# Issue order of the row-tiled, column-tiled attention score and shifted-score matmuls on the tensor engine

A Trainium2 kernel in raw Bass, reviewed for correctness before it was run.

## The reference

~~~python
import numpy as np
import jax
import jax.numpy as jnp
def _softmax(x, axis=-1):
    return jax.nn.softmax(x, axis=axis)
def _gelu(x):
    return jax.nn.gelu(x, approximate=True)
def _silu(x):
    return jax.nn.silu(x)
def _sigmoid(x):
    return jax.nn.sigmoid(x)
def _layernorm(x, axis=-1, eps=1e-05):
    m = jnp.mean(x, axis=axis, keepdims=True)
    v = jnp.var(x, axis=axis, keepdims=True)
    return (x - m) / jnp.sqrt(v + eps)
def _scatter_add(tgt, idx, src, axis=0):
    return tgt.at[idx].add(src)
def _segment_sum(src, seg, n):
    return jax.ops.segment_sum(src, seg, n)
kernel_name = 'mk_decoder_preln_d1_seqx_r8_d65315'
def setup_inputs(seed: int=0):
    np.random.seed(seed)
    _w = jnp.asarray
    def _rec_inputs():
        import jax
        import jax.numpy as jnp
        _rk = jax.random.key(seed)
        x = -0.0003929 + 0.9999 * jax.random.normal(jax.random.fold_in(_rk, 1), (16, 64, 128), jnp.float32)
        _lenS = 64 - jax.random.randint(jax.random.fold_in(_rk, 7), (16,), 0, max(1, 64 // 4) + 1, jnp.int32)
        _lenS2 = 64 - jax.random.randint(jax.random.fold_in(_rk, 8), (16,), 0, max(1, 64 // 4) + 1, jnp.int32)
        _ctx_1024P = jax.random.normal(jax.random.fold_in(_rk, 11), (16, 16, 128), jnp.float32)
        _ctx_1024c = jax.random.dirichlet(jax.random.fold_in(_rk, 511), 0.3 * jnp.ones((16,), jnp.float32), (16, 64))
        _ctx_1024t = jnp.einsum('bsk,bkd->bsd', _ctx_1024c, _ctx_1024P)
        _ctx_1024t = _ctx_1024t * jax.lax.rsqrt(jnp.mean(jnp.square(_ctx_1024t)) + 1e-12) * 0.953939
        ctx_1024 = 2.81802e-05 + 1.00001 * (_ctx_1024t + 0.3 * jax.random.normal(jax.random.fold_in(_rk, 611), (16, 64, 128), jnp.float32))
        return (x, ctx_1024)
    x, ctx_1024 = _rec_inputs()
    def _L0_attn_setup():
        import math
        import jax, jax.numpy as jnp
        import numpy as np
        HEADS = 16
        key = jax.random.key(seed)
        k1, k2, k3, k4, k5 = jax.random.split(key, 5)
        B, S, D = (2, 256, 128)
        return {'x': jax.random.normal(k1, (B, S, D), dtype=jnp.float32), 'Wqkv': jax.random.normal(k2, (3 * D, D), dtype=jnp.float32) * (1.0 / math.sqrt(D)), 'bqkv': jax.random.normal(k3, (3 * D,), dtype=jnp.float32) * 0.02, 'Wo': jax.random.normal(k4, (D, D), dtype=jnp.float32) * (1.0 / math.sqrt(D)), 'bo': jax.random.normal(k5, (D,), dtype=jnp.float32) * 0.02}
    _L0_attn_all = _L0_attn_setup()
    _L0_attn_in = {k: v for k, v in _L0_attn_all.items() if k in ('Wqkv', 'bqkv', 'Wo', 'bo')}
    del _L0_attn_all
    def _L0_xattn_setup():
        import jax, jax.numpy as jnp
        import numpy as np
        import math
        D_MODEL = 128
        N_HEADS = 16
        C = 1
        B, L = (8, 256)
        def _glorot(key, fan):
            lim = np.sqrt(6.0 / (fan + fan)).astype(np.float32)
            return jax.random.uniform(key, (fan, fan), jnp.float32, -lim, lim)
        key = jax.random.key(seed)
        ks = jax.random.split(key, 7)
        queries = jax.random.normal(ks[0], (B, L, D_MODEL), jnp.float32)
        keys = jax.random.normal(ks[1], (B, L, D_MODEL), jnp.float32)
        values = jax.random.normal(ks[2], (B, L, D_MODEL), jnp.float32)
        wq = _glorot(ks[3], D_MODEL)
        wk = _glorot(ks[4], D_MODEL)
        wv = _glorot(ks[5], D_MODEL)
        wo = _glorot(ks[6], D_MODEL)
        return {'queries': queries, 'keys': keys, 'values': values, 'wq': wq, 'wk': wk, 'wv': wv, 'wo': wo}
    _L0_xattn_all = _L0_xattn_setup()
    _L0_xattn_in = {k: v for k, v in _L0_xattn_all.items() if k in ('wq', 'wk', 'wv', 'wo')}
    del _L0_xattn_all
    def _L0_ffn_setup():
        import jax, jax.numpy as jnp
        import numpy as np
        DIM = 128
        NUM_EXPERTS = 8
        TOP_K = 2
        HIDDEN = 4 * DIM // TOP_K
        BS, SLEN = (1, 256)
        def _moe(x, gate_w, w_up, w_down, expert_bias):
            bs, slen, dim = x.shape
            xf = x.reshape(-1, dim)
            scores = jax.nn.sigmoid(xf @ gate_w.T)
            biased = scores + expert_bias
            _, sel = jax.lax.top_k(biased, TOP_K)
            top_scores = jnp.take_along_axis(scores, sel, axis=-1)
            def body(acc, ew):
                e, wu, wd = ew
                w_t = jnp.sum(jnp.where(sel == e, top_scores, 0.0), axis=-1)
                xe = xf * w_t[:, None]
                h = jnp.square(jax.nn.relu(xe @ wu.T))
                return (acc + h @ wd.T, None)
            out0 = jnp.zeros_like(xf)
            out, _ = jax.lax.scan(body, out0, (jnp.arange(NUM_EXPERTS), w_up, w_down))
            return out.reshape(bs, slen, dim)
        key = jax.random.key(seed)
        k0, k1, k2, k3 = jax.random.split(key, 4)
        x = jax.random.normal(k0, (BS, SLEN, DIM), dtype=jnp.float32)
        gate_w = jax.random.normal(k1, (NUM_EXPERTS, DIM), dtype=jnp.float32) * 0.02
        w_up = jax.random.normal(k2, (NUM_EXPERTS, HIDDEN, DIM), dtype=jnp.float32) * 0.02
        w_down = jax.random.normal(k3, (NUM_EXPERTS, DIM, HIDDEN), dtype=jnp.float32) * 0.02
        expert_bias = jnp.zeros((NUM_EXPERTS,), dtype=jnp.float32)
        return {'x': x, 'gate_w': gate_w, 'w_up': w_up, 'w_down': w_down, 'expert_bias': expert_bias}
    _L0_ffn_all = _L0_ffn_setup()
    _L0_ffn_in = {k: v for k, v in _L0_ffn_all.items() if k in ('gate_w', 'w_up', 'w_down', 'expert_bias')}
    del _L0_ffn_all
    return {'x': x, 'ctx_1024': ctx_1024, 'L0_attn_Wqkv': _L0_attn_in['Wqkv'], 'L0_attn_bqkv': _L0_attn_in['bqkv'], 'L0_attn_Wo': _L0_attn_in['Wo'], 'L0_attn_bo': _L0_attn_in['bo'], 'L0_xattn_wq': _L0_xattn_in['wq'], 'L0_xattn_wk': _L0_xattn_in['wk'], 'L0_xattn_wv': _L0_xattn_in['wv'], 'L0_xattn_wo': _L0_xattn_in['wo'], 'L0_ffn_gate_w': _L0_ffn_in['gate_w'], 'L0_ffn_w_up': _L0_ffn_in['w_up'], 'L0_ffn_w_down': _L0_ffn_in['w_down'], 'L0_ffn_expert_bias': _L0_ffn_in['expert_bias']}
def reference(x, ctx_1024, L0_attn_Wqkv, L0_attn_bqkv, L0_attn_Wo, L0_attn_bo, L0_xattn_wq, L0_xattn_wk, L0_xattn_wv, L0_xattn_wo, L0_ffn_gate_w, L0_ffn_w_up, L0_ffn_w_down, L0_ffn_expert_bias):
    import jax
    import jax.numpy as jnp
    def _L0_attn_ref(x, Wqkv, bqkv, Wo, bo):
        import math
        import jax, jax.numpy as jnp
        import numpy as np
        HEADS = 16
        B, S, D = x.shape
        H = HEADS
        hd = D // H
        qkv = x @ Wqkv.T + bqkv
        qkv = qkv.reshape(B, H, S, 3 * hd)
        q, k, v = jnp.split(qkv, 3, axis=-1)
        scores = jnp.einsum('bhsd,bhtd->bhst', q, k) * (1.0 / math.sqrt(hd))
        attn = jax.nn.softmax(scores, axis=-1)
        vals = jnp.einsum('bhst,bhtd->bhsd', attn, v)
        vals = vals.reshape(B, S, D)
        return vals @ Wo.T + bo
    def _L0_xattn_ref(queries, keys, values, wq, wk, wv, wo):
        import jax, jax.numpy as jnp
        import numpy as np
        import math
        D_MODEL = 128
        N_HEADS = 16
        C = 1
        B, L = (8, 256)
        def _glorot(key, fan):
            lim = np.sqrt(6.0 / (fan + fan)).astype(np.float32)
            return jax.random.uniform(key, (fan, fan), jnp.float32, -lim, lim)
        Bv, Lv, _ = queries.shape
        H = N_HEADS
        Dh = D_MODEL // N_HEADS
        Q = (queries @ wq).reshape(Bv, Lv, H, Dh).transpose(0, 2, 3, 1)
        K = (keys @ wk).reshape(Bv, Lv, H, Dh).transpose(0, 2, 3, 1)
        V = (values @ wv).reshape(Bv, Lv, H, Dh).transpose(0, 2, 3, 1)
        corr = jnp.fft.irfft(jnp.fft.rfft(Q, axis=-1) * jnp.conj(jnp.fft.rfft(K, axis=-1)), n=Lv, axis=-1)
        k_top = int(math.floor(C * math.log(Lv)))
        top_vals, top_idx = jax.lax.top_k(corr, k_top)
        w = jax.nn.softmax(top_vals, axis=-1)
        t = jnp.arange(Dh)
        out = jnp.zeros_like(V)
        for i in range(k_top):
            gather_idx = (t[None, None, :] - top_idx[..., i]) % Dh
            rolled = jnp.take_along_axis(V, gather_idx[..., None], axis=2)
            out = out + w[..., i, None] * rolled
        out = out.transpose(0, 2, 1, 3).reshape(Bv, Lv, D_MODEL)
        return out @ wo
    def _L0_ffn_ref(x, gate_w, w_up, w_down, expert_bias):
        import jax, jax.numpy as jnp
        import numpy as np
        DIM = 128
        NUM_EXPERTS = 8
        TOP_K = 2
        HIDDEN = 4 * DIM // TOP_K
        BS, SLEN = (1, 256)
        def _moe(x, gate_w, w_up, w_down, expert_bias):
            bs, slen, dim = x.shape
            xf = x.reshape(-1, dim)
            scores = jax.nn.sigmoid(xf @ gate_w.T)
            biased = scores + expert_bias
            _, sel = jax.lax.top_k(biased, TOP_K)
            top_scores = jnp.take_along_axis(scores, sel, axis=-1)
            def body(acc, ew):
                e, wu, wd = ew
                w_t = jnp.sum(jnp.where(sel == e, top_scores, 0.0), axis=-1)
                xe = xf * w_t[:, None]
                h = jnp.square(jax.nn.relu(xe @ wu.T))
                return (acc + h @ wd.T, None)
            out0 = jnp.zeros_like(xf)
            out, _ = jax.lax.scan(body, out0, (jnp.arange(NUM_EXPERTS), w_up, w_down))
            return out.reshape(bs, slen, dim)
        return _moe(x, gate_w, w_up, w_down, expert_bias)
    x = x + _L0_attn_ref(_layernorm(x, axis=-1), L0_attn_Wqkv, L0_attn_bqkv, L0_attn_Wo, L0_attn_bo)
    x = x + _L0_xattn_ref(_layernorm(x, axis=-1), ctx_1024, ctx_1024, L0_xattn_wq, L0_xattn_wk, L0_xattn_wv, L0_xattn_wo)
    x = x + _L0_ffn_ref(_layernorm(x, axis=-1), L0_ffn_gate_w, L0_ffn_w_up, L0_ffn_w_down, L0_ffn_expert_bias)
    return x
_drawn_inputs = setup_inputs
def setup_inputs(seed=0):
    import zlib
    import numpy as np
    out = dict(_drawn_inputs(seed))
    spreads = {'L0_ffn_expert_bias': (0.0, 0.8)}
    factors = {'L0_attn_bqkv': 2.886,
     'L0_attn_bo': 3.578,
     'L0_ffn_gate_w': 8.0,
     'L0_ffn_w_up': 8.0,
     'L0_ffn_w_down': 8.0}
    for name, (base, spread) in spreads.items():
        noise = np.random.default_rng([zlib.crc32(name.encode()), seed]).standard_normal(out[name].shape)
        drawn = base * np.exp(spread * noise) if base else spread * noise
        out[name] = jnp.asarray(drawn.astype(out[name].dtype))
    for name, factor in factors.items():
        out[name] = (out[name] * factor).astype(out[name].dtype)
    return out
~~~

## The kernel before

This version passed the check below.

Parts that the change does not touch are left out, as marked.

~~~python
from contextlib import ExitStack
import concourse.bass as bass
from concourse import mybir
ALU = mybir.AluOpType
ACT = mybir.ActivationFunctionType
F32 = mybir.dt.float32
BF16 = mybir.dt.bfloat16
U32 = mybir.dt.uint32
AX = mybir.AxisListType
P = 128
D = 128
B, L = 16, 64
TILES = B * L // P
CHUNKS = TILES // 2
J, HD = 16, 8
QUAD = 4
GROUPS = 8
S = 64
NB = 4
NF = 32
TOP = 4
EXPERTS, HIDDEN = 8, 256
EPS = 1e-5
SCALE = float(HD) ** -0.5
W_K, W_V, W_O2, W_Q, W_O, W_GATE = 0, 128, 256, 384, 512, 640
R_BQKV, R_BO, R_EBIAS, R_LEN = 0, 384, 512, 520
C_ID = 0
C_FWD = 128
C_INV = 256
C_REL = C_INV + 3 * NB * L
C_HEAD = C_REL + 8
C_IOTA = C_HEAD + J
C_POW = C_IOTA + 8
C_LEN = C_POW + 2
# ... lines 35 to 54 left out
STEPS = steps()
# ... lines 56 to 61 left out
def decoder_layer(nc, x, ctxt, w_qkv, w_mid, w_up, w_down, rows, consts, sel, idb, out):
    with ExitStack() as ctx:
        def sb(name, shape, dt=F32):
            return ctx.enter_context(nc.sbuf_tensor(name, shape, dt))
        def sem(name):
            return ctx.enter_context(nc.semaphore(name))
# ... lines 68 to 84 left out
        nat = sb("nat", [P, 2, 3, J, 32])
        bd = sb("bd", [P, 3, CHUNKS * GROUPS, 2 * S])
        negm = sb("negm", [P, CHUNKS, QUAD, GROUPS])
        negmT = sb("negmT", [32, CHUNKS, 2 * S])
        prob = sb("prob", [P, 2, QUAD, GROUPS, S])
        vbd = sb("vbd", [P, 2, GROUPS, P])
        onat = sb("onat", [P, 2, J, 32])
        rden = sb("rden", [P, 2, J, 2])
# ... lines 93 to 110 left out
        mixT = sb("mixT", [P, NB, D])
        ovT = sb("ovT", [P, 2, NB, HD, J // 2])
        xn3T = sb("xn3T", [P, TILES * P])
        eg = sb("eg", [P, CHUNKS, 2, EXPERTS])
# ... lines 115 to 129 left out
        ps = ctx.enter_context(nc.psum_tensor("ps", [P, 8, 512], F32))
        score_ps = [ps[:, 0, :], ps[:, 1, :]]
        shift_ps = [ps[:, 2, :], ps[:, 3, :]]
        work_ps = [ps[:, 4, :], ps[:, 7, :]]
        turn_ps = ps[:, 5, :]
# ... lines 135 to 185 left out
        def _(sp):
# ... lines 187 to 193 left out
            for name, a in STEPS:
                if name == "mt":
                    sp.wait_ge(turn_free, turn_at[("mt", a, 0)] + 1)
                    for r in range(QUAD):
                        sp.dma_start(bd[32 * r + HD:32 * r + HD + 1, 0, GROUPS * a:GROUPS * (a + 1), :],
                                     negmT[GROUPS * r:GROUPS * (r + 1), a, :]).then_inc(max_row[a], 16)
            for hf in range(2):
                sp.wait_ge(fin_ready, hf + 1)
# ... lines 202 to 204 left out
        def _(pool):
            nc.gpsimd.memset(nat[:], 0.0).then_inc(zeroed, 1)
            pool.wait_ge(zeroed, 1)
            nc.gpsimd.memset(nat[:, :, 1, :, HD:HD + 1], 1.0).then_inc(zeroed, 1)
            for t in range(2):
                nc.gpsimd.memset(nat[:, t, 2, :, 2 * HD + t:2 * HD + t + 1], 1.0).then_inc(zeroed, 1)
            def rsqrt(n):
                pool.wait_ge(stats_ready, 2 * (n + 1))
# ... lines 213 to 238 left out
        def _(act):
# ... lines 240 to 252 left out
            for name, a in STEPS:
# ... lines 254 to 271 left out
                if name == "shift":
                    for r in range(QUAD):
                        act.wait_ge(shift_full, 2 * a + r // 2 + 1)
                        if a >= 2:
                            act.wait_ge(work_full, work_at[("pv", a - 2, 0)] + 1)
                        nc.scalar.activation(prob[:, a % 2, r], shift_ps[r % 2].rearrange("p (h s) -> p h s", s=S), ACT.Exp,
                                             scale=SCALE).then_inc(shift_free, 1)
                if name == "vt2":
# ... lines 280 to 293 left out
                if name == "ov":
                    if a >= 2:
                        act.wait_ge(work_full, work_at[("y2", a - 2, 0)] + 1)
                    turn(name, a, ovT[:, a % 2].rearrange("p b d h -> p b h d"),
                         turn_ps[:, 0:NB * L].rearrange("p (b h d) -> p b h d", b=NB, d=HD))
                if name == "xt3":
                    turn(name, a, xn3T[:, 2 * P * a:2 * P * (a + 1)], turn_ps[:, 0:2 * P])
# ... lines 301 to 320 left out
        def _(dve):
# ... lines 322 to 350 left out
            for name, a in STEPS:
# ... lines 352 to 356 left out
                if name == "qkv":
# ... lines 358 to 360 left out
                    for t in range(2):
                        if a > 0:
                            dve.wait_ge(bd_ready, 6 * (a - 1) + 3 * (t + 1))
                        bias = row_sb[:, R_BQKV:R_BQKV + 3 * D].rearrange("p (c d) -> p c d", d=HD)
                        proj = work(name, a, t)[:, 0:3 * D].rearrange("p (c d) -> p c d", d=HD)
                        nc.vector.tensor_tensor(nat[:, t, 0:2, :, 0:HD].rearrange("p c j d -> p (c j) d"),
                                                proj[:, 0:2 * J], bias[:, 0:2 * J], ALU.add).then_inc(nat_ready, 1)
                        nc.vector.tensor_tensor(nat[:, t, 2, :, HD * t:HD * (t + 1)],
                                                proj[:, 2 * J:3 * J], bias[:, 2 * J:3 * J], ALU.add).then_inc(work_free, 1)
                        dve.wait_ge(nat_ready, 2 * a + t + 1)
                        dve.wait_ge(work_free, work_at[(name, a, t)] + 1)
                        for c in range(3):
                            nc.vector.transpose(
                                bd[:, c, GROUPS * a:GROUPS * (a + 1), S * t:S * (t + 1)].rearrange("p h (j r) -> p j h r", j=J),
                                nat[:, t, c, :, :]).then_inc(bd_ready, 1)
                if name == "score":
                    for r in range(QUAD):
                        dve.wait_ge(score_full, 2 * a + r // 2 + 1)
                        nc.vector.tensor_reduce(negm[:, a, r, :], score_ps[r % 2].rearrange("p (h s) -> p h s", s=S), AX.X, ALU.max,
                                                negate=True).then_inc(score_free, 1)
                if name == "pv":
                    nc.vector.transpose(onat[:, a % 2], work(name, a).rearrange("p (h j r) -> p j h r", h=GROUPS, j=J)).then_inc(work_free, 1)
                    dve.wait_ge(work_free, work_at[(name, a, 0)] + 1)
                    nc.vector.reciprocal(rden[:, a % 2], onat[:, a % 2, :, 2 * HD:2 * HD + 2]).then_inc(rden_ready, 1)
                    dve.wait_ge(rden_ready, a + 1)
                    if a >= 2:
                        dve.wait_ge(turn_full, turn_at[("vt2", a - 2, 0)] + 1)
                    for g in range(2):
                        nc.vector.tensor_tensor(
                            vals[:, a % 2, g].rearrange("p (j d) -> p j d", d=HD), onat[:, a % 2, :, HD * g:HD * (g + 1)],
                            rden[:, a % 2, :, g:g + 1].broadcast_to([P, J, HD]), ALU.mult).then_inc(vals_ready, 1)
                if name == "wo":
                    if a == 0:
                        dve.wait_ge(xb_ready, 1)
                    both = x1[:, 2 * a:2 * a + 2, :]
                    nc.vector.tensor_tensor(both, work(name, a)[:, 0:2 * D].rearrange("p (t n) -> p t n", n=D), both,
                                            ALU.add).then_inc(work_free, 1)
                    dve.wait_ge(work_free, work_at[(name, a, 0)] + 1)
                if name == "dft":
                    stats(norms, x1, a)
                    normalise(norms, xn[:, 1], x1, a)
                    norms += 1
                if name == "qp":
                    if a >= 2:
                        dve.wait_ge(work_full, work_at[("corr", a - 2, 0)] + 1)
                    dve.wait_ge(side_free, side_at[("cproj", a, 0)] + 1)
                    spec = work(name, a)
                    nc.vector.tensor_tensor(prod[:, a % 2, 0:2, :], spec[:, 0:2 * D].rearrange("p (i c) -> p i c", c=D),
                                            kv[:, a, 0:2 * D].rearrange("p (i c) -> p i c", c=D), ALU.mult).then_inc(prod_ready, 1)
                    nc.vector.tensor_tensor(prod[:, a % 2, 3, :], spec[:, 0:D], kv[:, a, D:2 * D], ALU.mult).then_inc(prodc_ready, 1)
                    nc.vector.tensor_tensor(prod[:, a % 2, 2, :], spec[:, D:2 * D], kv[:, a, 0:D], ALU.mult).then_inc(work_free, 1)
                    dve.wait_ge(prodc_ready, 2 * a + 1)
                    dve.wait_ge(work_free, work_at[(name, a, 0)] + 1)
                    nc.vector.tensor_tensor(prod[:, a % 2, 2, :], prod[:, a % 2, 2, :], prod[:, a % 2, 3, :],
                                            ALU.subtract).then_inc(prodc_ready, 1)
                if name == "corr":
                    corr = work(name, a)[:, 0:NB * L].rearrange("p (b s) -> p b s", s=L)
                    for b in range(NB):
                        nc.vector.max(topv[:, a, b, :], corr[:, b, :]).then_inc(top_val, 1)
                    for b in range(NB):
                        dve.wait_ge(top_val, NB * a + b + 1)
                        last = nc.vector.max_index(topi[:, a, b, :], topv[:, a, b, :], corr[:, b, :])
                    last.then_inc(work_free, 1)
                    dve.wait_ge(work_free, work_at[(name, a, 0)] + 1)
                    nc.vector.tensor_tensor(dif[:, a], topv[:, a, :, 0:TOP], topv[:, a, :, 0:1].broadcast_to([P, NB, TOP]),
                                            ALU.subtract).then_inc(dif_ready, 1)
                    link(nc.vector.tensor_single_scalar(topr[:, a], topi[:, a], HD - 1, ALU.bitwise_and))
                    if a == 0:
                        dve.wait_ge(ld_con, 16)
                    for b in range(NB):
                        last = nc.vector.tensor_tensor(
                            hit[:, a, b], topr[:, a, b, 0:TOP].unsqueeze(1).broadcast_to([P, 8, TOP]),
                            con[:, C_REL:C_REL + 8].unsqueeze(2).broadcast_to([P, 8, TOP]), ALU.is_equal)
                        if b < NB - 1:
                            link(last)
                    link(last)
                    dve.wait_ge(ex_ready, a + 1)
                    link(nc.vector.tensor_reduce(exs[:, a], ex[:, a], AX.X, ALU.add))
                    link(nc.vector.reciprocal(exr[:, a], exs[:, a]))
                    link(nc.vector.tensor_tensor(wgt[:, a], ex[:, a], exr[:, a].unsqueeze(2).broadcast_to([P, NB, TOP]), ALU.mult))
                    link(nc.vector.tensor_tensor(hitw[:, a], hit[:, a], wgt[:, a].unsqueeze(2).broadcast_to([P, NB, 8, TOP]), ALU.mult))
                    nc.vector.tensor_reduce(w8[:, a], hitw[:, a], AX.X, ALU.add).then_inc(w8_ready, 1)
                if name == "y2":
                    dve.wait_ge(work_free, work_at[("wo", a, 0)] + 1)
                    nc.vector.tensor_tensor(x2[:, 2 * a:2 * a + 2, :], work(name, a)[:, 0:2 * D].rearrange("p (t n) -> p t n", n=D),
                                            x1[:, 2 * a:2 * a + 2, :], ALU.add).then_inc(work_free, 1)
                    dve.wait_ge(work_free, work_at[(name, a, 0)] + 1)
                if name == "xt3":
                    stats(norms, x2, a)
                    dve.wait_ge(turn_full, turn_at[("xt", a, 0)] + 1)
                    normalise(norms, xn[:, 0], x2, a)
                    norms += 1
                if name == "gate":
                    dve.wait_ge(turn_free, turn_at[(name, a, 0)] + 1)
                    link(nc.vector.tensor_scalar(eg1[:, a], eg[:, a], 1.0, None, ALU.add))
                    link(nc.vector.reciprocal(gate[:, a], eg1[:, a]))
                    link(nc.vector.tensor_tensor(biased[:, a], gate[:, a],
                                                 row_sb[:, R_EBIAS:R_EBIAS + EXPERTS].unsqueeze(1).broadcast_to([P, 2, EXPERTS]), ALU.add))
                    for t in range(2):
                        link(nc.vector.max(bestv[:, a, t], biased[:, a, t]))
                        link(nc.vector.max_index(besti[:, a, t], bestv[:, a, t], biased[:, a, t]))
                    for t in range(2):
                        link(nc.vector.tensor_tensor(pick[:, a, t], besti[:, a, t, 0:2].unsqueeze(1).broadcast_to([P, EXPERTS, 2]),
                                                     con[:, C_IOTA:C_IOTA + 8].unsqueeze(2).broadcast_to([P, EXPERTS, 2]), ALU.is_equal))
                    link(nc.vector.tensor_reduce(picked[:, a], pick[:, a], AX.X, ALU.add))
                    link(nc.vector.tensor_tensor(wtok[:, a], picked[:, a], gate[:, a], ALU.mult))
                    part = [wsplit[:, a, :, EXPERTS * i:EXPERTS * (i + 1)] for i in range(3)]
                    link(nc.vector.tensor_copy(part[0], wtok[:, a]))
                    link(nc.vector.tensor_tensor(rest[:, a, 0], wtok[:, a], part[0], ALU.subtract))
                    link(nc.vector.tensor_copy(part[1], rest[:, a, 0]))
                    link(nc.vector.tensor_tensor(rest[:, a, 1], rest[:, a, 0], part[1], ALU.subtract))
                    nc.vector.tensor_copy(part[2], rest[:, a, 1]).then_inc(split_ready, 1)
                if name == "moe":
                    if a == 0:
                        expert_input(0)
                    if a + 1 < 2 * EXPERTS:
                        expert_input(a + 1)
                    if a < 2 * EXPERTS:
                        for c in range(2):
                            k = 2 * a + c
                            dve.wait_ge(z_free, k + 1)
                            if a >= 2:
                                dve.wait_ge(down_done, a - 1)
                            nc.vector.tensor_tensor(hid[:, k % 4, :], rel[:, k % 2, :], rel[:, k % 2, :], ALU.mult).then_inc(hid_ready, 1)
                    if a in (EXPERTS + 1, 2 * EXPERTS):
                        hf = a // (2 * EXPERTS)
                        dve.wait_ge(work_full, n_work + hf + 1)
                        nc.vector.tensor_tensor(fin[:, 4 * hf:4 * hf + 4, :],
                                                work_ps[(n_work + hf) % 2].rearrange("p (t n) -> p t n", n=D),
                                                x2[:, 4 * hf:4 * hf + 4, :], ALU.add).then_inc(fin_ready, 1)
        @block.tensor
        def _(pe):
            def bank(name, a, part=0):
                use = work_at[(name, a, part)]
                if use >= 2:
                    pe.wait_ge(work_free, use - 1)
                return work_ps[use % 2]
            def turn_bank(name, a):
                use = turn_at[(name, a, 0)]
                if use:
                    pe.wait_ge(turn_free, use)
                return turn_ps
            def side_bank(name, a, part):
                use = side_at[(name, a, part)]
                if use:
                    pe.wait_ge(side_free, use)
                return side_ps
            def turned(name, a):
                pe.wait_ge(turn_free, turn_at[(name, a, 0)] + 1)
            mm = nc.tensor.matmul
            norms = 0
            def broadcast(i):
                hf, e = divmod(i, EXPERTS)
                if i == 0:
                    pe.wait_ge(ld_sel, 32)
                    pe.wait_ge(shift_free, QUAD * CHUNKS)
                if i:
                    pe.wait_ge(wb_free, i)
                turned("wt", 2 * hf + 1)
                mm(wb_ps, selb[:, e, :], wT[:, 4 * P * hf:4 * P * (hf + 1)], start=True, stop=True).then_inc(wb_full, 1)
            for name, a in STEPS:
                if name in ("xt", "dft", "xt3"):
                    norms += 1
                if name in ("xt", "xt3"):
                    if name == "xt" and a == 0:
                        pe.wait_ge(ld_id, 16)
                    pe.wait_ge(norm_ready, 2 * norms)
                    ps_t = turn_bank(name, a)
                    for t in range(2):
                        last = nc.tensor.transpose(ps_t[:, P * t:P * (t + 1)], xn[:, 0, 2 * a + t, :], ident)
                    last.then_inc(turn_full, 1)
                if name == "qkv":
                    if a == 0:
                        pe.wait_ge(ld_wqkv, 16)
                    turned("xt", a)
                    for t in range(2):
                        mm(bank(name, a, t)[:, 0:3 * D], xt[:, a % 2, P * t:P * (t + 1)], wqkv_sb[:], start=True,
                           stop=True).then_inc(work_full, 1)
                if name == "cdft":
                    if a == 0:
                        pe.wait_ge(ld_c, 16)
                        pe.wait_ge(ld_con, 16)
                    ps_t = turn_bank(name, a)
                    spec = ps_t[:, 0:2 * P].rearrange("p (i t f) -> p i t f", i=2, t=2)
                    for t in range(2):
                        mm(spec[:, :, t, :], c_sb[:, 2 * a + t, :], con[:, C_FWD:C_FWD + 2 * 2 * NF].rearrange("p (i f) -> p i f", i=2),
                           start=True, stop=True)
                        last = nc.tensor.transpose(ps_t[:, 2 * P + P * t:2 * P + P * (t + 1)], c_sb[:, 2 * a + t, :], ident)
                    last.then_inc(turn_full, 1)
                if name == "cproj":
                    if a == 0:
                        pe.wait_ge(ld_mid, 16)
                    turned("cdft", a)
                    ps_s = side_bank(name, a, 0)
                    for i in range(2):
                        mm(ps_s[:, D * i:D * (i + 1)], cx[:, a % 2, P * i:P * (i + 1)], wmid_sb[:, W_K:W_K + D], start=True, stop=True)
                    mm(ps_s[:, 2 * P:4 * P], wmid_sb[:, W_V:W_V + D], cx[:, a % 2, 2 * P:4 * P], start=True,
                       stop=True).then_inc(side_full, 1)
                if name == "score":
                    pe.wait_ge(bd_ready, 6 * (a + 1))
                    for pair in range(2):
                        n = 2 * a + pair
                        if n:
                            pe.wait_ge(score_free, 2 * n)
                        for h in range(GROUPS):
                            for i in range(2):
                                q = 32 * (2 * pair + i)
                                for g in range(2):
                                    cols = slice(S * g, S * (g + 1))
                                    last = mm(score_ps[i][cols, S * h:S * (h + 1)], bd[q:q + HD, 0, GROUPS * a + h, cols],
                                              bd[q:q + HD, 1, GROUPS * a + h, cols], start=True, stop=True)
                        last.then_inc(score_full, 1)
                if name == "mt":
                    pe.wait_ge(score_free, QUAD * (a + 1))
                    ps_t = turn_bank(name, a)
                    nc.tensor.transpose(ps_t[0:32, 0:P], negm[:, a].rearrange("p r h -> p (r h)"), ident).then_inc(turn_full, 1)
                if name == "shift":
                    pe.wait_ge(max_row[a], 16 * QUAD)
                    for pair in range(2):
                        n = 2 * a + pair
                        if n:
                            pe.wait_ge(shift_free, 2 * n)
                        for h in range(GROUPS):
                            for i in range(2):
                                q = 32 * (2 * pair + i)
                                for g in range(2):
                                    cols = slice(S * g, S * (g + 1))
                                    last = mm(shift_ps[i][cols, S * h:S * (h + 1)], bd[q:q + HD + 1, 1, GROUPS * a + h, cols],
                                              bd[q:q + HD + 1, 0, GROUPS * a + h, cols], start=True, stop=True)
                        last.then_inc(shift_full, 1)
                if name == "vtr":
                    pe.wait_ge(bd_ready, 6 * (a + 1))
                    for half in range(2):
                        ps_s = side_bank(name, a, half)
                        for h in range(4):
                            last = nc.tensor.transpose(ps_s[:, P * h:P * (h + 1)], bd[:, 2, GROUPS * a + 4 * half + h, :], ident)
                        last.then_inc(side_full, 1)
                if name == "pv":
                    pe.wait_ge(side_free, side_at[("vtr", a, 1)] + 1)
                    o_ps = bank(name, a)
                    for r in range(QUAD):
                        pe.wait_ge(shift_free, QUAD * a + r + 1)
                        for h in range(GROUPS):
                            last = mm(o_ps[32 * r:32 * r + 32, S * h:S * (h + 1)], vbd[:, a % 2, h, 32 * r:32 * r + 32],
                                      prob[:, a % 2, r, h, :], start=True, stop=True)
                    last.then_inc(work_full, 1)
                if name == "vt2":
                    pe.wait_ge(vals_ready, 2 * (a + 1))
                    ps_t = turn_bank(name, a)
                    for t in range(2):
                        last = nc.tensor.transpose(ps_t[:, P * t:P * (t + 1)], vals[:, a % 2, t, :], ident)
                    last.then_inc(turn_full, 1)
                if name == "wo":
                    turned("vt2", a)
                    y_ps = bank(name, a)
                    for t in range(2):
                        last = mm(y_ps[:, D * t:D * (t + 1)], valsT[:, a % 2, P * t:P * (t + 1)], wmid_sb[:, W_O:W_O + D],
                                  start=True, stop=True)
                    last.then_inc(work_full, 1)
                if name == "dft":
                    pe.wait_ge(norm_ready, 2 * norms)
                    ps_t = turn_bank(name, a)
                    spec = ps_t[:, 0:2 * P].rearrange("p (i t f) -> p i t f", i=2, t=2)
                    for t in range(2):
                        last = mm(spec[:, :, t, :], xn[:, 1, 2 * a + t, :],
                                  con[:, C_FWD:C_FWD + 2 * 2 * NF].rearrange("p (i f) -> p i f", i=2), start=True, stop=True)
                    last.then_inc(turn_full, 1)
                if name == "qp":
                    turned("dft", a)
                    q_ps = bank(name, a)
                    for i in range(2):
                        last = mm(q_ps[:, D * i:D * (i + 1)], qf[:, a % 2, P * i:P * (i + 1)], wmid_sb[:, W_Q:W_Q + D],
                                  start=True, stop=True)
                    last.then_inc(work_full, 1)
                if name == "corr":
                    pe.wait_ge(prod_ready, a + 1)
                    pe.wait_ge(prodc_ready, 2 * (a + 1))
                    c_ps = bank(name, a)
                    for i in range(3):
                        last = mm(c_ps[:, 0:NB * L], prod[:, a % 2, i, :], con[:, C_INV + NB * L * i:C_INV + NB * L * (i + 1)],
                                  start=(i == 0), stop=(i == 2))
                    last.then_inc(work_full, 1)
                if name == "g":
                    pe.wait_ge(mix_ready, a + 1)
                    ps_t = turn_bank(name, a)
                    for b in range(NB):
                        last = nc.tensor.transpose(ps_t[:, D * b:D * (b + 1)], mix[:, a % 2, b].rearrange("p h e -> p (h e)"), ident)
                    last.then_inc(turn_full, 1)
                if name == "ov":
                    turned("g", a)
                    ps_t = turn_bank(name, a)
                    for b in range(NB):
                        for odd in range(2):
                            last = mm(ps_t[L * odd:L * (odd + 1), L * b:L * (b + 1)], kv[:, a, 2 * P + L * b:2 * P + L * (b + 1)],
                                      mixT[:, b, :].rearrange("p (h o d) -> p o h d", o=2, d=HD)[:, odd], start=True, stop=True)
                    last.then_inc(turn_full, 1)
                if name == "y2":
                    turned("ov", a)
                    y_ps = bank(name, a)
                    for t in range(2):
                        last = mm(y_ps[:, D * t:D * (t + 1)], ovT[:, a % 2, 2 * t:2 * t + 2].rearrange("p b d h -> p (b d h)"),
                                  wmid_sb[:, W_O2:W_O2 + D], start=True, stop=True)
                    last.then_inc(work_full, 1)
                if name == "gate":
                    turned("xt3", a)
                    ps_t = turn_bank(name, a)
                    for t in range(2):
                        last = mm(ps_t[:, EXPERTS * t:EXPERTS * (t + 1)], xn3T[:, P * (2 * a + t):P * (2 * a + t + 1)],
                                  wmid_sb[:, W_GATE:W_GATE + EXPERTS], start=True, stop=True)
                    last.then_inc(turn_full, 1)
                if name == "wt":
                    pe.wait_ge(split_ready, a + 1)
                    ps_t = turn_bank(name, a).bitcast(BF16)
                    if a == 0:
                        pe.wait_ge(ld_sel, 32)
                    for t in range(2):
                        last = nc.tensor.transpose(ps_t[0:3 * EXPERTS, P * t:P * (t + 1)], wsplit[:, a, t, :], identb[:])
                    last.then_inc(turn_full, 1)
                if name == "moe":
                    if a == 0:
                        pe.wait_ge(ld_up, 16)
                        pe.wait_ge(ld_dn, 16)
                        pe.wait_ge(score_free, QUAD * CHUNKS)
                        broadcast(0)
                    if a + 1 < 2 * EXPERTS:
                        broadcast(a + 1)
                    if a < 2 * EXPERTS:
                        pe.wait_ge(wb_free, a + 1)
                        for c in range(2):
                            k = 2 * a + c
                            if k >= 3:
                                pe.wait_ge(z_free, k - 2)
                            up = mm(z_ps[k % 3], wup_sb[:, a % EXPERTS, P * c:P * (c + 1)], xe[:, a % 2, :], start=True, stop=True)
                            up.then_inc(z_full, 1)
                    if a > 0:
                        i = a - 1
                        hf, e = divmod(i, EXPERTS)
                        if e == 0:
                            if hf == 0:
                                pe.wait_ge(side_free, len(side_at))
                            else:
                                pe.wait_ge(turn_free, len(turn_at))
                        for c in range(2):
                            pe.wait_ge(hid_ready, 2 * i + c + 1)
                            dn = mm(acc_ps[hf], wdn_sb[:, e, c, :], hid[:, (2 * i + c) % 4, :], start=(e == 0 and c == 0),
                                    stop=(e == EXPERTS - 1 and c == 1))
                        dn.then_inc(down_done, 1)
                    if a in (EXPERTS + 1, 2 * EXPERTS):
                        hf = a // (2 * EXPERTS)
                        pe.wait_ge(acct_ready, hf + 1)
                        use = n_work + hf
                        if hf == 0:
                            pe.wait_ge(work_free, n_work)
                        for t in range(4):
                            last = nc.tensor.transpose(work_ps[use % 2][:, P * t:P * (t + 1)], accT[:, P * t:P * (t + 1)], ident)
                        last.then_inc(work_full, 1)
def constants():
    import ml_dtypes
    import numpy as np
    con = np.zeros((P, C_LEN), np.float64)
    con[:, C_ID:C_ID + P] = np.eye(P)
    l, f = np.arange(L), np.arange(NF)
    ang = 2 * np.pi * np.outer(l, f) / L
    alt = np.where(l % 2 == 0, 1.0, -1.0)
    re, im = np.cos(ang), -np.sin(ang)
    im[:, 0] = alt
    for b in range(2):
        con[L * b:L * (b + 1), C_FWD + NF * b:C_FWD + NF * (b + 1)] = re
        con[L * b:L * (b + 1), C_FWD + 2 * NF + NF * b:C_FWD + 2 * NF + NF * (b + 1)] = im
    wre = 2 * np.cos(ang).T / L
    wre[0] = 1.0 / L
    wim = wre.copy()
    wim[0] = alt / L
    wx = -2 * np.sin(ang).T / L
    for b in range(NB):
        for i, w in enumerate((wre, wim, wx)):
            con[NF * b:NF * (b + 1), C_INV + NB * L * i + L * b:C_INV + NB * L * i + L * (b + 1)] = w
    c = np.arange(P)
    con[:, C_REL:C_REL + 8] = (c[:, None] - np.arange(8)) % 8
    con[:, C_HEAD:C_HEAD + J] = c[:, None] // HD == np.arange(J)
    con[:, C_IOTA:C_IOTA + 8] = np.arange(8)
    con[:, C_POW:C_POW + 2] = -0.5
    sel = np.zeros((3, EXPERTS, EXPERTS, P), np.float32)
    for e in range(EXPERTS):
        sel[:, e, e, :] = 1
    return con.astype(np.float32), sel.reshape(3 * EXPERTS, EXPERTS * P).astype(ml_dtypes.bfloat16)
def kernel(x, ctx_1024, L0_attn_Wqkv, L0_attn_bqkv, L0_attn_Wo, L0_attn_bo, L0_xattn_wq, L0_xattn_wk, L0_xattn_wv,
           L0_xattn_wo, L0_ffn_gate_w, L0_ffn_w_up, L0_ffn_w_down, L0_ffn_expert_bias):
    import ml_dtypes
    import numpy as np
    import concourse.bacc as bacc
    from concourse.bass_utils import run_bass_kernel_spmd
    def regroup(w):
        return w.reshape(J, 3, HD, -1).transpose(1, 0, 2, 3).reshape(3 * D, -1)
    wq, wk, wv, wo = (np.asarray(w) for w in (L0_xattn_wq, L0_xattn_wk, L0_xattn_wv, L0_xattn_wo))
    con, sel = constants()
    arrays = {
        "x": np.asarray(x).reshape(B * L, D),
        "ctxt": np.asarray(ctx_1024).reshape(B * L, D),
        "w_qkv": regroup(np.asarray(L0_attn_Wqkv)).T,
        "w_mid": np.concatenate([wk, wv, wo, wq, np.asarray(L0_attn_Wo).T, np.asarray(L0_ffn_gate_w).T], axis=1),
        "w_up": np.asarray(L0_ffn_w_up).transpose(2, 0, 1).reshape(P, EXPERTS * HIDDEN),
        "w_down": np.asarray(L0_ffn_w_down).reshape(EXPERTS, D, 2, P).transpose(3, 0, 2, 1).reshape(P, EXPERTS * 2 * D),
        "rows": np.concatenate([regroup(np.asarray(L0_attn_bqkv)[:, None])[:, 0], np.asarray(L0_attn_bo),
                                np.asarray(L0_ffn_expert_bias)]),
        "consts": con,
        "sel": sel,
        "idb": np.eye(P).astype(ml_dtypes.bfloat16),
    }
    nc = bacc.Bacc("TRN2", target_bir_lowering=False, num_devices=1)
    args = {}
    for name, a in arrays.items():
        arrays[name] = a = np.ascontiguousarray(a)
        args[name] = nc.dram_tensor(name, a.shape, mybir.dt.from_np(a.dtype), kind="ExternalInput").ap()
    out = nc.dram_tensor("out", (B * L, D), F32, kind="ExternalOutput").ap()
    decoder_layer(nc, out=out, **args)
    got = run_bass_kernel_spmd(nc, [arrays], core_ids=[0])
    return got.results[0]["out"].reshape(B, L, D)
~~~

## The change

The self-attention scores, and the scores with the row maximum subtracted, are built from small float32 matmuls with a contraction of 8 or 9 rows. They use two 32-row strips of the array and two 64-column halves at a time. The change issues the four matmuls of a head group with the column half as the outer index and the row strip as the inner one. Neighbouring instructions then always fall on different row strips and different PSUM banks, so they can overlap in the array. Operands, destinations and semaphores stay as they were.

~~~diff
--- before.py
+++ after.py
@@ -562,14 +562,12 @@
                         n = 2 * a + pair
                         if n:
                             pe.wait_ge(score_free, 2 * n)
                         for h in range(GROUPS):
-                            for i in range(2):
-                                q = 32 * (2 * pair + i)
-                                for g in range(2):
-                                    cols = slice(S * g, S * (g + 1))
-                                    last = mm(score_ps[i][cols, S * h:S * (h + 1)], bd[q:q + HD, 0, GROUPS * a + h, cols],
-                                              bd[q:q + HD, 1, GROUPS * a + h, cols], start=True, stop=True)
+                            for g, i in ((0, 0), (0, 1), (1, 0), (1, 1)):
+                                q, cols = 32 * (2 * pair + i), slice(S * g, S * (g + 1))
+                                last = mm(score_ps[i][cols, S * h:S * (h + 1)], bd[q:q + HD, 0, GROUPS * a + h, cols],
+                                          bd[q:q + HD, 1, GROUPS * a + h, cols], start=True, stop=True)
                         last.then_inc(score_full, 1)
                 if name == "mt":
                     pe.wait_ge(score_free, QUAD * (a + 1))
                     ps_t = turn_bank(name, a)
@@ -580,14 +578,12 @@
                         n = 2 * a + pair
                         if n:
                             pe.wait_ge(shift_free, 2 * n)
                         for h in range(GROUPS):
-                            for i in range(2):
-                                q = 32 * (2 * pair + i)
-                                for g in range(2):
-                                    cols = slice(S * g, S * (g + 1))
-                                    last = mm(shift_ps[i][cols, S * h:S * (h + 1)], bd[q:q + HD + 1, 1, GROUPS * a + h, cols],
-                                              bd[q:q + HD + 1, 0, GROUPS * a + h, cols], start=True, stop=True)
+                            for g, i in ((0, 0), (0, 1), (1, 0), (1, 1)):
+                                q, cols = 32 * (2 * pair + i), slice(S * g, S * (g + 1))
+                                last = mm(shift_ps[i][cols, S * h:S * (h + 1)], bd[q:q + HD + 1, 1, GROUPS * a + h, cols],
+                                          bd[q:q + HD + 1, 0, GROUPS * a + h, cols], start=True, stop=True)
                         last.then_inc(shift_full, 1)
                 if name == "vtr":
                     pe.wait_ge(bd_ready, 6 * (a + 1))
                     for half in range(2):
~~~

## The check

The check is the build for the chip, then a run in the instruction-level simulator with its race detector on. The run must end, and the outputs must be finite and agree with the reference within bounds. The ways it can end:

A. it passes
B. a data race: two accesses to the same memory (SBUF, PSUM or DRAM) that nothing orders, a PSUM bank conflict among them
C. a semaphore race: a wait that different increments can meet, or an increment or clear that is not ordered with a wait and can change what the wait sees
D. deadlock or hang: instructions wait on each other for ever, whether the build finds the cycle, the simulator stops, or the run times out
E. NaN or inf turns up in an output or on the way
F. wrong values: finite, but they differ from the reference by more than the check allows
G. a read of memory that was never written or still holds another tile's data, or an access out of bounds
H. the build refuses the kernel: no space, an operand or instruction that the hardware rules do not allow, or a check of the builder such as low-precision accumulation
I. the chip stops the program with an error

## The review, before the run

The change permutes four matmuls inside the `for h in range(GROUPS)` body, once under `score` and once under `shift`. The old order of (i, g) was (0,0), (0,1), (1,0), (1,1). The new order is (0,0), (1,0), (0,1), (1,1).

**PSUM banks between row tiles (highest risk).** The Trainium skill's PSUM page says two row tiles must not write one bank and quadrant at the same time. The new order puts two row strips with the same column half next to each other, so this has to be checked.
- The destination is `score_ps[i]` or `shift_ps[i]`, so strip `q = 32 * (2 * pair + i)` writes bank 0 or 1 (2 or 3 for shift) according to `i`.
- For pair 0, strip 0 always goes to the first bank and strip 32 to the second. For pair 1 it is strips 64 and 96.
- The sequence of banks is 0, 1, 0, 1 over every `h`. Two different strips never share a bank within a pair.
- Strip 64 takes over bank 0 from strip 0 only after `pe.wait_ge(score_free, 2 * n)`, or `shift_free` for shift. That wait follows the reader, which itself waited for the earlier matmuls.

**Written bits.** Every matmul has `start=True, stop=True` and forms a complete group. A start clears bits over its bank and the two quadrants of its 64 partitions, and clears no data. No later matmul accumulates there, so order has no effect. Each pair has 8 × 4 = 32 matmuls, and they write 32 disjoint blocks of 64 partitions by 64 columns, which fill both banks. Nothing is left unwritten or written twice.

**Completion signal.** `last.then_inc(score_full, 1)` and its shift counterpart stay at the level of the `h` loop. `last` is still (g=1, i=1, h=7), the same instruction as before. The tensor-engine page says matmuls start and complete in program order, so one increment covers all 32. The earlier version relied on the same property over the same four tiles.

**Counts.**
- `score_full` gets one increment per pair, two per `a`. The vector engine waits for `2 * a + r // 2 + 1`: 1, 1, 2, 2 for a = 0.
- `score_free` gets one per `r`, so two per pair. PE waits for 2, 4, 6 and so on at n = 1, 2, 3.
- `shift_full` and `shift_free` follow the same arithmetic with the scalar engine. No increment or wait was added, removed or moved.

**Operand readiness.** `score` still waits `bd_ready` at `6 * (a + 1)`, which is two token tiles times three transposes. `shift` still waits for `max_row[a]` at 64, four DMAs of 16, before it reads row `q + HD`. Both waits precede the reordered loop.

**Indices and Python.** `q` and `cols` are computed before use from the same expressions. The tuple `for g, i in ((0, 0), (0, 1), (1, 0), (1, 1))` covers all four combinations with the names in the right order. The lhs and rhs planes remain 0 and 1 for score, 1 and 0 for shift. Reusing `g` and `i` disturbs nothing, since later branches rebind them before reading.

**Stationary operand.** Each matmul has its own stationary slice, set by q, h and cols. Neither order lets a matmul depend on weights left by its neighbour.

**Build rules.** Start partitions 0, 32, 64, 96 on the input side and 0, 64 on the output side are unchanged, as are shapes and dtype.

**Numerics.** Each output element is still one 8- or 9-term contraction with the same operands, so results do not depend on the order.

**Deadlock.** No wait sits inside the permuted body, so the cross-engine wait graph is unchanged.

The place that deserves the least trust is the adjacency of `(0, 0), (0, 1)`: two row strips, same column half, possibly in flight together. The bank index `[i]` closes it.

Chances: A 96%, B 2%, C 0.3%, D 0.3%, E 0.2%, F 0.6%, G 0.2%, H 0.2%, I 0.2%.

Forecast: A.

## The result

The version passed the check.

## Which parts matter

Each of these was run through the same check:

- the change without its part at lines 566 to 571 (from `for i in range(2):`) of the kernel before: passed the check
- the change without its part at lines 584 to 589 (from `for i in range(2):`) of the kernel before: passed the check

## Why

The change permutes four independent matmuls inside each trip of `for h in range(GROUPS)`. It passes because nothing outside that trip depends on their order. The version before, the full change, and the change with either half left out all passed, so both orders pass in each of the two steps.

**Banks and row strips.** In the old order, (i, g) went (0,0), (0,1), (1,0), (1,1). Matmuls sharing a column half were never neighbours. Now (g, i) goes (0,0), (0,1), (1,0), (1,1), so two row strips with the same 64 output partitions are issued back to back.
- The Trainium skill's PSUM page says different row tiles must not write one bank at the same time.
- The destination `score_ps[i][cols, S * h:S * (h + 1)]` sends strip i = 0 to bank 0 and i = 1 to bank 1. `shift_ps[i]` does the same with banks 2 and 3.
- Selecting the bank by `pair` would have sent both strips to the same block of one bank. The second result would then overwrite the first, and the row tiles would meet in one bank and quadrant (not run).

**Reuse by the next pair.** Strips 64 and 96 write the banks that strips 0 and 32 used. `pe.wait_ge(score_free, 2 * n)` and `pe.wait_ge(shift_free, 2 * n)` hold them back. Two reads per pair each add one, so n = 1 needs 2 and n = 2 needs 4. These waits stand before the permuted body and were not edited.

**Coverage.** The literal tuple names each combination once. Over eight values of `h` this gives 32 blocks of 64 by 64, which is exactly two banks of 128 by 512. Repeating (1, 0) in place of (1, 1) would leave the upper 64 partitions of the second bank unwritten. The first reduce there would then read memory never written (not run). Swapping the loop names to `for i, g in` would merely restore the old order.

**Written bits.** Each matmul carries `start=True, stop=True`, so none accumulates on another. A start clears bits and leaves data alone, so the result of a neighbouring block survives.

**Completion.** `last.then_inc(score_full, 1)` is outside the `h` loop, and `last` is still h = 7, g = 1, i = 1. The tensor-engine page says matmuls finish in program order, so one increment speaks for all 32. Moved into the innermost loop over `g, i`, it would add 32 per pair. The vector engine's wait for `2 * a + r // 2 + 1` would then pass while matmuls were still writing (not run).

**Numbers.** Each output element comes from one contraction of 8 rows, or 9 in `shift`, over the same slices. No sum is regrouped.

**Not settled.** No run shows a time, so whether the new order is faster is open. Passing shows that this order is accepted; it does not show which of the guards above the check would have noticed if broken.

## On a chip

The skill's PSUM page says row tiles that write one bank and quadrant together give an error or silently wrong sums on silicon. The code keeps the two strips in separate banks by `[i]`, so that hazard should not arise, but no chip run is shown. How far these float32 matmuls overlap in the array, and what the new order gains, also rests on nothing shown.

## The review in hindsight

The forecast was right. The deciding step was to find what the new order makes adjacent, two row strips with the same column half, and then read the bank from the destination: "The sequence of banks is 0, 1, 0, 1 over every `h`."

The review then followed the reuse of the banks by the second pair to `pe.wait_ge(score_free, 2 * n)`. It also checked that `last` is the same instruction as before, which keeps the single increment sound. Counting 32 disjoint blocks closed the question of unwritten PSUM.

No real flaw shows. The two runs with a half left out agree with its treatment of `score` and `shift` as separate permutations of the same kind.

## What to carry to other kernels

When matmuls on different row strips are reordered, list the pairs that become neighbours, and any others that can be in flight together with no wait between them, and work out bank and quadrant for each from its destination. Different row tiles must not write the same bank and quadrant together. Check that the new index list names every combination once, and that the instruction carrying the only completion increment is still the last one issued. Check too whether each matmul is a complete accumulation group, because where one accumulates on another the order can matter through the written bits.
